# A change to a kernel

A Trainium2 kernel in raw Bass. Each change is traced through the code before it is run; then its result is given, and at the end why.

## The inputs

The reference program's inputs, by name, type and shape:

~~~text
x: float32 [50000, 128]
src: int32 [25000]
dst: int32 [25000]
edge_attr_64: float32 [25000, 64]
L0_gnn_W: float32 [128, 320]
L0_gnn_b: float32 [128]
L1_gnn_kernel: float32 [128, 128]
L1_gnn_kernel_attention: float32 [256, 1]
L2_gnn_W1l: float32 [128, 128]
L2_gnn_b1: float32 [128]
L2_gnn_W1r: float32 [128, 128]
L2_gnn_W2l: float32 [128, 128]
L2_gnn_b2: float32 [128]
L2_gnn_W2r: float32 [128, 128]
L3_gnn_qw: float32 [4, 128, 32]
L3_gnn_kw: float32 [4, 128, 32]
L3_gnn_ln_gamma: float32 [128]
L3_gnn_ln_beta: float32 [128]
L3_gnn_out_w: float32 [128, 128]
L3_gnn_out_b: float32 [128]
~~~

## The kernel

This version passes the check below. Parts that the changes do not touch are left out, as marked.

~~~python
import concourse.bass as bass
from concourse import mybir
from contextlib import ExitStack
P = 128
F = 128
FE = 64
N_NODES = 50000
N_EDGES = 25000
T = 196
FULL_P = N_EDGES // T
LAST_T = N_EDGES - FULL_P * T
SLOTS = P * T
J = 4
STEPS = T // J
DJ = 8
DENSE_FULL = N_NODES // (P * DJ)
# ... lines 17 to 22 stand in the diff
EPS = 1e-5
FAR = 1 << 20
PAD_NODE = 65535
LOW = 1e30
STEEP = 32.0
TIE = 11.0 / 128
# ... lines 29 to 35 stand in the diff
    def first_use(self):
        return isinstance(self.k, int) and self.k == 0
    def index(self):
        return 2 * self.k + self.b
class Back(Step):
    def index(self):
        return (2 * self.k + self.b) * -1 + (STEPS - 1)
def back(g):
    return Back(g.k, g.b)
def step(s):
    return Step(s // 2, s % 2, s % 4, s // 4)
class Signal:
    def __init__(self, sem, base, per):
        self.sem, self.base, self.per = sem, base, per
    def at(self, steps):
        return self.base + self.per * steps
class Ring:
    def __init__(self, sems, base, n, steps, dense=False):
        self.sems, self.base, self.n, self.dense = sems, base, n, dense
        self.end = [base[0] + 16 * n * ((steps + 1) // 2), base[1] + 16 * n * (steps // 2)]
        if dense:
            self.end[DENSE_FULL % 2] += 16 * n * (len(TAIL_PARTS) - 1)
def is_tail(g):
    return isinstance(g.k, int) and g.index() == DENSE_FULL
def parts(g):
    return TAIL_PARTS if is_tail(g) else ((0, P),)
class Quad:
    def __init__(self, sems, base, n, steps):
        self.sems, self.base, self.n = sems, base, n
        self.end = [base[q] + 16 * n * ((steps - q + 3) // 4) for q in range(4)]
def wait_quad(eng, quad, g):
    eng.wait_ge(quad.sems[g.q], 16 * quad.n * g.of4 + (quad.base[g.q] + 16 * quad.n))
def wait_done(eng, signal, g):
    eng.wait_ge(signal.sem, signal.per * g.index() + (signal.base + signal.per))
def wait_part(eng, signal, g, part):
    eng.wait_ge(signal.sem, signal.per * g.index() + (signal.base + part))
def wait_free(eng, signal, g):
    if not g.first_use():
        eng.wait_ge(signal.sem, signal.per * g.index() + (signal.base - signal.per))
    elif signal.base:
        eng.wait_ge(signal.sem, signal.base)
def wait_previous(eng, signal, g):
    if not (isinstance(g.k, int) and g.index() == 0 and signal.base == 0):
        eng.wait_ge(signal.sem, signal.per * g.index() + signal.base)
def wait_landed(eng, ring, g):
    if ring.dense and is_tail(g):
        eng.wait_ge(ring.sems[g.b], ring.end[g.b])
    else:
        eng.wait_ge(ring.sems[g.b], 16 * ring.n * g.k + (ring.base[g.b] + 16 * ring.n))
def wait_drained(eng, ring, g):
    if not g.first_use() or ring.base[g.b]:
        eng.wait_ge(ring.sems[g.b], 16 * ring.n * g.k + ring.base[g.b])
def wait_all(eng, ring):
    for b in range(2):
        eng.wait_ge(ring.sems[b], ring.end[b])
# ... lines 91 to 113 stand in the diff
        for lag, stage in stages:
            if 0 <= s - lag < STEPS:
                stage(step(s - lag))
def edges(*stages):
# ... lines 118 to 123 stand in the diff
    return (lag, stage, DENSE_STEPS)
def gnn_program(nc, x, src, dst, edge_attr, w0, b0, w_gat, att, w1l, b1, w1r, w2l, b2, w2r,
                qw, kw, gamma, beta, out_w, out_b, out):
    fp32 = mybir.dt.float32
    bf16 = mybir.dt.bfloat16
# ... lines 129 to 133 left out
    with ctx:
        def sb(name, shape, dt=fp32):
            return ctx.enter_context(nc.sbuf_tensor(name, shape, dt))
        def sem(name):
            return ctx.enter_context(nc.semaphore(name))
# ... lines 139 to 144 left out
        x1_table, x2_table, h1_table, x3_table = (table(f"{n}_table", SLOTS + N_NODES) for n in ("x1", "x2", "h1", "x3"))
        y_nodes = table("y_nodes", N_NODES)
# ... lines 147 to 158 left out
        def dense_p(g):
            return TAIL_P if is_tail(g) else P
        def node_rows(tab, base, g):
            pn = dense_p(g)
            rows = tab[bass.ds(g.index() * (P * DJ) + base, pn * DJ), :]
            return rows.rearrange("(p j) f -> p j f", p=pn)
# ... lines 165 to 230 left out
        node_in, node_sums, node_out, node_h1, node_y = (dense_ring(f"node_{n}", w) for n, w in (
# ... lines 232 to 240 left out
        gate = ring("gate")
# ... lines 242 to 244 left out
        same = [t[:, :, :, :].rearrange("p b j f -> p (b j f)").rearrange("p (j i) -> p j i", j=J) for t in (node_h1, node_y)]
# ... lines 246 to 249 left out
        earlier = sb("earlier", [P, (J - 1) * P + P])
        sums = ring("sums", ACC_W)
        key4 = sb("key4", [P, 2, 5, J])
        add_idx = sb("add_idx", [P, 2, J], i32)
        junk = sb("junk", [P, 2, J, F])
# ... lines 255 to 261 stand in the diff
        newton = sb("newton", [P, 2, 3, J + DJ])
        hit4 = sb("hit4", [P, 2, 2 * J])
        gaps = node_sums[:, :, :, :].rearrange("p b j f -> p (b j f)")[:, 0:2 * J * (T + 1)].rearrange("p (b j c) -> p b j c", b=2, j=J)
        src_row = node_h1[:, 0, :, :].rearrange("p j f -> p (j f)").rearrange("p (b e) -> p b e", b=2)
        past = same_bf[:, :, 0, :]
# ... lines 267 to 278 left out
        ea_tail = junk[0:LAST_T, 0, 0, 0:FE]
        fix_ready, dummies_zero = sem("fix_ready"), sem("dummies_zero")
        PER = {"accd": J, "spread": J, "dpe": 2, "dact": 2, "newton": 11}
        def norm(k, inverted=True):
            return [f"{k}_{n}" for n in ("bn", "ve", "rt", "nm")] + [f"{k}_rc"] * inverted
        LAYERS = {
            "nodes1": dict(front=["n_bn", "n_ve", "n_nm", "n_row"], rings=dict(n_in=1, n_out=1, n_zero=1), steps=DENSE_STEPS),
            "msg": dict(front=["probe", "dpe", "dact", "found", "tr_a", "cp_a", "tr_b", "cp_b", "tr_e", "cp_e", "mm", "sig", "msgd"],
                        back=["accd", "pre", "newd", "e_bn", "e_ve", "e_cn", "e_nm", "newton"],
                        rings=dict(gathered=J, eain=3, srow_in=1, dumped=1, stored=1), quads=dict(quad=J)),
            "gat": dict(front=["score", "e0", "e1", "e2", "expd", "msgd", "keyd", "bcd", "tr_a", "samed", "rep0", "rep1",
                               "rep2", "rep3", "mm", "cp_a", "mm2", "cp_b", "w_hi", "w_r1", "w_mid", "w_r2", "w_lo", "same_bf",
                               "spread"],
                        rings=dict(gathered=J, own=1), parts=dict(added=16 * J)),
            "x2": dict(front=["rcs", "rc0", "rc1", "pre", "newd"] + norm("e"), rings=dict(gathered=J, own=1, stored=1)),
            "nodes2": dict(front=["n_rcs", "n_rc0", "n_rc1", "n_pre", "x2tp", "x2tc", "h1p", "h1tc", "h1tp", "h1c", "yp", "y", "n_row"] + norm("n"),
# ... lines 295 to 301 stand in the diff
                         rings=dict(own=1, stored=1), quads=dict(quad=J)),
            "nodes4": dict(front=norm("n") + ["n_pre", "n_row"], rings=dict(n_in=1, n_out=1), steps=DENSE_STEPS),
            "att2": dict(front=["msgd"],
                         back=["accd", "rcp", "rcp2", "pre", "msg0", "tr_a", "cp_a", "mm", "pre2", "newd"]
                         + norm("n") + norm("a"),
                         rings=dict(qin=1, own=1, dumped=1, scattered=WJ), steps=WIDE_STEPS, per=dict(accd=WJ)),
        }
        sems, counts, flow = {}, {}, {}
        for layer, use in LAYERS.items():
            flow[layer] = {}
            steps = use.get("steps", STEPS)
            for kind, total in (("front", steps), ("back", steps + 1)):
                for n in use.get(kind, []):
                    if n not in sems:
                        sems[n], counts[n] = sem(n), 0
                    per = use.get("per", PER).get(n, 1)
                    flow[layer][n] = Signal(sems[n], counts[n], per)
                    counts[n] += per * total
# ... lines 320 to 326 stand in the diff
                    sems[n], counts[n] = sem4(n), [0, 0, 0, 0]
                flow[layer][n] = Quad(sems[n], counts[n], m, steps)
# ... lines 329 to 334 stand in the diff
        FIX, LAST_B = Step(STEPS // 2, STEPS % 2), (STEPS - 1) % 2
        WIDE_FIX, WIDE_LAST_B = Step(WIDE_STEPS // 2, WIDE_STEPS % 2), (WIDE_STEPS - 1) % 2
        own4 = [rows[:, b, :, :] for rows in (own_rows, own2_rows) for b in range(2)]
        src4 = [rows[:, b, :, :] for rows in (src_rows, sums) for b in range(2)]
        block = ctx.enter_context(nc.Block())
        def fours(ap, g):
            return ap[:, bass.ds(g.index() * J, J)]
# ... lines 342 to 346 left out
        def sevens(ap, g):
            return ap[:, bass.ds(g.index() * WJ, WJ)]
        def wide_rows(tab, width, g):
            v = tab[0:SLOTS, :].rearrange("(p t) f -> p t f", p=P)
            return v[:, bass.ds(g.index() * WJ, WJ), 0:width]
# ... lines 352 to 354 left out
        def _(sp):
# ... lines 356 to 360 left out
            for lo, hi in pieces:
                sp.dma_start(src_i[lo:hi, :], src_p[lo:hi]).then_inc(src_in, 16)
            sp.dma_start(src_i[FULL_P:P, 0:LAST_T], last_src).then_inc(src_in, 16)
            for lo, hi in pieces:
                sp.dma_start(dst_i[lo:hi, 1:T + 1], by_p[lo:hi]).then_inc(dst_in, 16)
            sp.dma_start(dst_i[FULL_P:P, 1:LAST_T + 1], last_dst).then_inc(dst_in, 16)
            for lo, hi in pieces:
                sp.dma_start(prev_i[lo + 1:hi + 1, :], by_p[lo:hi]).then_inc(dst_in, 16)
            with nc.allow_non_contiguous_dma(reason="one value a partition"):
                for lo, hi in ((0, 112), (112, FULL_P - 1)):
                    sp.dma_start(dst_i[lo:hi, T + 1:T + 2], by_p[lo + 1:hi + 1, 0:1]).then_inc(next_in, 16)
                sp.dma_start(dst_i[FULL_P - 1:FULL_P, T + 1:T + 2], last_dst[:, 0:1]).then_inc(next_in, 16)
# ... lines 373 to 388 left out
            sp.dma_start(ea_last[0:LAST_T, :], ea_tail).then_inc(tail_out, 16)
            sp.wait_ge(consts_made, 3)
            sp.dma_start(ea_last[LAST_T:T, :], zeros[0:T - LAST_T, 0:FE]).then_inc(tail_out, 16)
# ... lines 392 to 395 left out
            def dump_and_store(L, tab):
                def dump(g):
                    wait_done(sp, L["accd"], g)
                    sp.dma_start(acc_rows(g), acc[:, g.b, :, :]).then_inc(L["dumped"].sems[g.b], 16)
                def store(g):
                    wait_done(sp, L["newd"], g)
                    sp.dma_start(slot_rows(tab, g), new_rows[:, g.b, :, :]).then_inc(L["stored"].sems[g.b], 16)
                return dump, store
            def load_nodes(D, tab, base, used):
                def load(g):
                    wait_free(sp, D[used], g)
                    for lo, hi in parts(g):
                        sp.dma_start(node_in[lo:hi, g.b, :, :], node_rows(tab, base, g)[lo:hi]).then_inc(D["n_in"].sems[g.b], 16)
                return load
            def store_nodes(D, tab, base):
                def store(g):
                    wait_done(sp, D["n_row"], g)
                    for lo, hi in parts(g):
                        sp.dma_start(node_rows(tab, base, g)[lo:hi], node_out[lo:hi, g.b, :, :]).then_inc(D["n_out"].sems[g.b], 16)
                return store
            D = flow["nodes1"]
            def zero_sums(g):
                wait_drained(sp, D["n_zero"], g)
                sp.dma_start(sums_rows(g), zeros[:, :]).then_inc(D["n_zero"].sems[g.b], 16)
# ... lines 420 to 423 left out
            def load_src_row(g):
                wait_free(sp, L["probe"], g)
                settle(sp)
                sp.dma_start(src_row[:, g.b, :], src_line[bass.ds(g.index() * (J * P), J * P)].partition_broadcast(P))\
                    .then_inc(L["srow_in"].sems[g.b], 16)
            ea_v = edge_attr[0:cut, :].rearrange("(p t) f -> p (t f)", p=FULL_P)
            ea_end = ea_last.rearrange("(p t) f -> p (t f)", p=1)
            def load_ea(g):
                wait_free(sp, L["tr_e"], g)
                at = bass.ds(g.index() * (J * FE), J * FE)
                for lo, hi in ((0, 112), (112, FULL_P)):
                    sp.dma_start(ea_rows[lo:hi, g.b, :, :], ea_v[lo:hi, at]).then_inc(L["eain"].sems[g.b], 16)
                sp.dma_start(ea_rows[FULL_P:P, g.b, :, :], ea_end[:, at]).then_inc(L["eain"].sems[g.b], 16)
            dump, store = dump_and_store(L, x1_table)
            pipeline(sp, DENSE_FULL, edges((0, load_src_row), (0, load_ea)) + [nodes(0, load_nodes(D, x, 0, "n_row"))] + edges((2, dump), (3, store))
                     + [nodes(1, zero_sums), nodes(2, store_nodes(D, x1_table, SLOTS))])
            def load_own(L, signal, tab, to, ring):
                def load(g):
                    wait_free(sp, signal, g)
                    sp.dma_start(to[:, g.b, :, :], slot_rows(tab, g)).then_inc(ring.sems[g.b], 16)
# ... lines 444 to 447 left out
            def load_own_back(L, tab, to):
                def load(g):
                    wait_free(sp, L["spread"], g)
                    sp.dma_start(to[:, g.b, :, :], slot_rows(tab, back(g))).then_inc(L["own"].sems[g.b], 16)
                return load
            pipeline(sp, STEPS, edges((0, load_own_back(L, x1_table, own2_rows))))
            L, D = flow["x2"], flow["nodes2"]
            wait_all(sp, flow["nodes1"]["n_out"])
            sp.wait_ge(flow["gat"]["added"].sem, flow["gat"]["added"].at(STEPS))
            load_x1 = load_nodes(D, x1_table, SLOTS, "n_row")
            def load_x1_sums(g):
                wait_free(sp, D["n_pre"], g)
                for lo, hi in parts(g):
                    sp.dma_start(node_sums[lo:hi, g.b, :, :], node_rows(gat_sums, 0, g)[lo:hi]).then_inc(D["n_in"].sems[g.b], 16)
                load_x1(g)
            def store_h1(g):
                wait_done(sp, D["h1c"], g)
# ... lines 465 to 484 stand in the diff
            dump, store = dump_and_store(L, x3_table)
            h1_own = load_own(L, L["tr_b"], h1_table, own_rows, L["own"])
            x2_own = load_own(L, L["pre"], x2_table, own2_rows, L["own2"])
            def both(g):
                h1_own(g)
                x2_own(g)
# ... lines 491 to 496 stand in the diff
                wait_done(sp, L["newd"], g)
                sp.dma_start(slot_rows(q_rows, back(g)), new_rows[:, g.b, :, :]).then_inc(L["stored"].sems[g.b], 16)
            pipeline(sp, DENSE_FULL, edges((0, load_own_back(L, x3_table, own_rows))) + [nodes(0, load_nodes(D, x3_table, SLOTS, "n_row"))]
                     + edges((2, store_q)) + [nodes(2, store_nodes(D, out, 0))])
            L = flow["att2"]
            wait_all(sp, flow["att1"]["stored"])
            def load_q(g):
                wait_free(sp, L["msgd"], g)
                sp.dma_start(node_in[:, g.b, 0:WJ, :], wide_rows(q_rows, F, g)).then_inc(L["qin"].sems[g.b], 16)
            def dump_wide(g):
                wait_done(sp, L["accd"], g)
                sp.dma_start(wide_rows(acc_dump, ACC_W, g), wide_acc[g.b][:, 0:WJ, :]).then_inc(L["dumped"].sems[g.b], 16)
            def load_x3(g):
                wait_free(sp, L["pre2"], g)
                sp.dma_start(wide_own[g.b][:, 0:WJ, :], wide_rows(x3_table, F, g)).then_inc(L["own"].sems[g.b], 16)
            pipeline(sp, WIDE_STEPS, wide_edges((0, load_q), (1, dump_wide), (1, load_x3)))
# ... lines 513 to 515 left out
        def _(pool):
# ... lines 517 to 548 left out
            def gather(L, g, indices, tab, to, width=F):
                settle(pool)
                for j in range(J):
                    g_.indirect_dma_start(
                        out=to[:, g.b, j, 0:width], out_offset=None, in_=tab,
                        in_offset=bass.IndirectOffsetOnAxis(ap=indices(j), axis=0)).then_inc(L["gathered"].sems[g.b], 16)
            def gather4(L, g, indices, tab, to4, used):
                if g.index() >= 4:
                    pool.wait_ge(L[used].sem, L[used].at(g.index() - 3))
                for j in range(J):
                    g_.indirect_dma_start(
                        out=to4[g.q][:, j, 0:F], out_offset=None, in_=tab,
                        in_offset=bass.IndirectOffsetOnAxis(ap=indices(j), axis=0)).then_inc(L["quad"].sems[g.q], 16)
# ... lines 562 to 572 left out
            def fix_scatter(L, tab, idx, rows, n, out_ring="stored", made=new_rows[:, FIX.b, 0, :], steps=STEPS):
                wait_all(pool, L[out_ring])
                pool.wait_ge(L["newd"].sem, L["newd"].at(steps + 1))
# ... lines 576 to 591 left out
            wait_all(pool, flow["nodes1"]["n_out"])
# ... lines 593 to 598 left out
            def add_sums(g):
                wait_done(pool, G["cp_b"], g)
                wait_done(pool, G["rep2"], g)
                if not (isinstance(g.k, int) and g.index() == 0):
                    pool.wait_ge(G["added"].sem, G["added"].per * g.index())
# ... lines 604 to 621 left out
            wait_all(pool, flow["nodes2"]["n_out"])
            unrolled(pool, (0, gather_sources(L, x2_table[:, :])))
            n = fix_gather(L, fix_read, x2_table[:, :])
            fix_scatter(L, h1_table[:, :], fix_write, SLOTS, n)
            L = flow["sage2"]
            wait_all(pool, flow["nodes2"]["n_h1"])
            unrolled(pool, (0, gather_sources(L, h1_table[:, :])))
            n = fix_gather(L, fix_read, h1_table[:, :], x2_table[:, :])
# ... lines 630 to 635 stand in the diff
            L = flow["att2"]
            wait_all(pool, flow["nodes4"]["n_out"])
            def scatter_rows(g):
                wait_done(pool, L["newd"], g)
                settle(pool)
                for j in range(WJ):
                    t = g.index() * WJ + j
                    g_.indirect_dma_start(
                        out=out[:, :], out_offset=bass.IndirectOffsetOnAxis(ap=out_index[:, t:t + 1], axis=0),
                        in_=wide_new[:, g.b, j, :], in_offset=None,
                        bounds_check=N_NODES - 1, oob_is_err=False).then_inc(L["scattered"].sems[g.b], 16)
            for s in range(WIDE_STEPS):
                scatter_rows(step(s))
            n = fix_gather(L, fix_read, x3_table[:, :])
            fix_scatter(L, out[:, :], fix_out, N_NODES, n, "scattered", wide_new[:, WIDE_FIX.b, 0, :], WIDE_STEPS)
        @block.tensor
        def _(pe):
# ... lines 653 to 686 left out
            def carry(L, width, used, steps=STEPS, last=acc[:, LAST_B, J - 1, :]):
                pe.wait_ge(L["accd"].sem, L["accd"].at(steps))
                pe.wait_ge(used.sem, used.at(steps))
# ... lines 690 to 714 left out
            def probe(h):
                def make(g):
                    wait_done(pe, L["probe"], g)
                    wait_part(pe, L["dact"], g, h)
                    for i in range(2):
                        out_c, t = slice(i * (T + 1), (i + 1) * (T + 1)), 2 * h + i
                        lhs = past[:, g.b, t * P:(t + 1) * P]
                        te.matmul(ps[2][1][:, out_c], lhs, rise_hi[:, :], start=True, stop=False)
                        last = te.matmul(ps[2][1][:, out_c], lhs, rise_lo[:, :], start=False, stop=True)
                    last.then_inc(L["dpe"].sem, 1)
# ... lines 725 to 776 left out
            def nodes_y(g):
# ... lines 778 to 891 left out
        def _(act):
            sc = nc.scalar
            act.wait_ge(cols_in, 16 * 5)
            sc.activation(sbeta_col, beta_col, ACT.Silu).then_inc(act_prep, 1)
            def roots(L, k):
                def root(g, jn=None):
                    pn, jn = dense_p(g) if k == "n" else P, jn or (J if k == "e" else DJ)
                    wait_done(act, L[f"{k}_ve"], g)
                    at = NORM[k][1][0:pn, g.b, 0:jn]
                    sc.activation(at, at, ACT.Sqrt).then_inc(L[f"{k}_rt"].sem, 1)
                return root
            def normed_rows(L, k, rows, to, made, out_ring=None, used=(), root_of=None):
                def make(g, jn=None):
                    pn, jn = dense_p(g) if k == "n" else P, jn or (J if k == "e" else DJ)
                    root = root_of(g) if root_of else NORM[k][1][:, g.b, :]
                    if out_ring:
                        wait_drained(act, L[out_ring], g)
                    for signal in used:
                        wait_free(act, L[signal], g)
                    wait_done(act, L[f"{k}_nm"], g)
                    for j in range(jn):
                        last = sc.activation(to[0:pn, g.b, j, :], rows[0:pn, g.b, j, 0:F], ACT.Identity,
                                             bias=NORM[k][2][0:pn, g.b, j:j + 1], scale=root[0:pn, j:j + 1])
                    last.then_inc(L[made].sem, 1)
                return make
            def copy_out(L, g, bank, to, produced, copied, free, jn=J):
                wait_done(act, L[produced], g)
                wait_free(act, L[free], g)
                sc.activation(to[:, g.b, 0:jn * F], ps[bank][g.b][:, 0:jn * F], ACT.Copy).then_inc(L[copied].sem, 1)
            L = flow["msg"]
            def copy_ends(g):
# ... lines 923 to 925 left out
                sc.activation(t_e[0:FE, g.b, :], ps[2][0][0:FE, :], ACT.Copy).then_inc(L["cp_e"].sem, 1)
# ... lines 927 to 931 left out
            def count_past(h):
                def make(g):
                    if h == 0:
                        wait_free(act, L["found"], g)
                    wait_part(act, L["dpe"], g, h + 1)
                    for i in range(2):
                        j, at = 2 * h + i, i * (T + 1)
                        sc.activation(gaps[:, g.b, j, 0:T], ps[2][1][:, at:at + T], ACT.Tanh, bias=one_of(srcb, g, j), scale=-STEEP,
                                      accum_out=hit4[:, g.b, j:j + 1])
                    sc.activation(hit4[:, g.b, J + 2 * h:J + 2 * h + 2], ps[2][1][:, T:2 * T + 2:T + 1], ACT.Copy).then_inc(L["dact"].sem, 1)
# ... lines 942 to 949 left out
            def exp_scores(g):
# ... lines 951 to 953 left out
                sc.activation(edge4[:, g.b, 4, :], edge4[:, g.b, 3, :], ACT.Exp).then_inc(L["expd"].sem, 1)
# ... lines 955 to 967 left out
            def gat_copy_sums(g):
                wait_done(act, L["mm"], g)
                wait_free(act, L["mm2"], g)
                sc.activation(t_c[:, g.b, :], ps[2][g.b][:, :], ACT.Copy).then_inc(L["cp_a"].sem, 1)
            def gat_copy_projected(g):
                if not g.first_use():
                    act.wait_ge(L["added"].sem, L["added"].per * (g.index() - 1))
# ... lines 975 to 988 left out
            def nodes_copy_x2t(g):
                wait_done(act, D["x2tp"], g)
                wait_free(act, D["h1p"], g)
                for h, c in banks:
                    last = sc.activation(node_x2t[:, g.b, c], ps[0][h][:, :], ACT.Copy)
                last.then_inc(D["x2tc"].sem, 1)
            def nodes_relu(g):
                wait_done(act, D["h1p"], g)
                wait_free(act, D["h1tp"], g)
                for h, c in banks:
                    last = sc.activation(node_h1t[:, g.b, c], ps[1][h][:, :], ACT.Relu, bias=b1_col)
                last.then_inc(D["h1tc"].sem, 1)
            def nodes_copy_h1(g):
                pn = dense_p(g)
                wait_done(act, D["h1tp"], g)
                wait_drained(act, D["n_h1"], g)
                for h, _ in banks:
# ... lines 1006 to 1016 stand in the diff
                copy_out(L, g, 1, t_b, "tr_b", "cp_b", "mm", jn)
            def sage_relu(g, jn=J):
                wait_done(act, L["mm"], g)
                wait_free(act, L["mm2"], g)
                sc.activation(t_c[:, g.b, 0:jn * F], ps[2][g.b][:, 0:jn * F], ACT.Relu, bias=b1_col).then_inc(L["cp_c"].sem, 1)
            def h1_rows(g, jn=J):
                wait_done(act, L["mm2"], g)
                wait_drained(act, L["stored"], g)
# ... lines 1025 to 1033 stand in the diff
            L = flow["sage2"]
            new_x3, root = normed_rows(L, "e", pre, new_rows, "newd", "stored"), roots(L, "e")
            pipeline(act, STEPS, edges((3, new_x3), (2, root), (0, sage_copies)))
            sage_copies(FIX, 1)
            root(FIX, 1)
# ... lines 1039 to 1043 left out
            def queries_keys_out(g):
# ... lines 1045 to 1047 left out
                if g.first_use():
                    act.wait_ge(opened, 4)
                sc.activation(new_rows[:, g.b, :, :].rearrange("p j f -> p (j f)"), ps[2][g.b][:, :], ACT.Copy)\
                    .then_inc(L["newd"].sem, 1)
                wait_done(act, L["mm2"], g)
                sc.activation(gate[:, g.b, :, :].rearrange("p j f -> p (j f)"), ps[3][g.b][:, :], ACT.Copy,
                              scale=float(HID) ** -0.5).then_inc(L["cp_c"].sem, 1)
# ... lines 1055 to 1061 left out
            wait_all(act, flow["nodes4"]["n_out"])
            def silu(g, jn=WJ):
                wait_done(act, L["tr_a"], g)
                wait_free(act, L["mm"], g)
                for lo in range(0, jn, J):
                    n = min(J, jn - lo) * F
                    last = sc.activation(wide_t[g.b][:, lo * F:lo * F + n], ps[g.b][lo // J][:, 0:n], ACT.Silu,
                                         bias=beta_col, scale=gamma_col)
# ... lines 1070 to 1084 left out
        def _(dve):
# ... lines 1086 to 1091 left out
            first, last_ = d[:, 1:2], d[:, T:T + 1]
# ... lines 1093 to 1143 left out
            def stats(L, k, g, rows, pn, n):
                wait_free(dve, L[f"{k}_nm"], g)
                for j in range(0, n, 2):
                    last = v.bn_stats(NORM[k][0][0:pn, g.b, j:j + 2, :].rearrange("p j c -> p (j c)"),
                                      rows[0:pn, g.b, j:j + 2, 0:F].rearrange("p j f -> p f j"))
                last.then_inc(L[f"{k}_bn"].sem, 1)
            def variances(L, k, g, pn, n, root):
                wait_done(dve, L[f"{k}_bn"], g)
                v.tensor_scalar(root[0:pn, 0:n], NORM[k][0][0:pn, g.b, 0:n, 2], 1.0 / F, EPS, ALU.mult, ALU.add).then_inc(L[f"{k}_ve"].sem, 1)
# ... lines 1153 to 1157 left out
            def shift_of(L, k, g, pn, n, root):
                v.scalar_tensor_tensor(NORM[k][2][0:pn, g.b, 0:n], NORM[k][0][0:pn, g.b, 0:n, 1], -1.0, root, ALU.mult, ALU.mult)\
                    .then_inc(L[f"{k}_nm"].sem, 1)
# ... lines 1161 to 1163 left out
            def shifts(L, k, only_canon=False):
                def make(g, jn=None):
                    pn, jn = dense_p(g) if k == "n" else P, jn or (J if k == "e" else DJ)
                    at = NORM[k][1][0:pn, g.b, 0:jn]
                    wait_done(dve, L[f"{k}_rt"], g)
                    v.reciprocal(at, at).then_inc(L[f"{k}_rc"].sem, 1)
                    wait_done(dve, L[f"{k}_rc"], g)
                    if only_canon:
                        canon_only(L, g, at, jn)
                    shift_of(L, k, g, pn, jn, at)
                return make
            def node_moments(D):
                def make(g):
                    wait_landed(dve, D["n_in"], g)
                    wait_free(dve, D["n_row"], g)
                    moments((D, "n", g, node_in, dense_p(g), DJ))
                return make
# ... lines 1181 to 1294 left out
            def bias_parts(i, parts):
                def make(g):
                    for j in range(J):
                        last = v.scalar_tensor_tensor(parts[:, j, :], bias_lo[:, i, :], ident[0:3, 2:3], bias_mid[:, i, :], ALU.mult, ALU.add)
                    link(last)
# ... lines 1300 to 1396 left out
            def add_indices(g):
                if not g.first_use():
                    dve.wait_ge(L["added"].sem, L["added"].per * (g.index() - 1))
                wait_done(dve, L["rep3"], g)
                v.tensor_tensor(add_idx[:, g.b, :], key4[:, g.b, 4, :], dummy_rows[:, :], ALU.add).then_inc(L["rep2"].sem, 1)
            def weight_part(i):
                def make(g):
                    if i == 0:
                        wait_done(dve, L["expd"], g)
                        wait_free(dve, L["mm"], g)
                    if i:
                        wait_done(dve, L[("w_r1", "w_r2")[i - 1]], g)
                    left = w_left[:, g.b, i - 1, :] if i else edge4[:, g.b, 4, :]
                    v.tensor_copy(w_parts[:, g.b, i, :], left).then_inc(L[("w_hi", "w_mid", "w_lo")[i]].sem, 1)
                return make
            def weight_rest(i):
                def make(g):
                    wait_done(dve, L[("w_hi", "w_mid")[i]], g)
                    left = w_left[:, g.b, i - 1, :] if i else edge4[:, g.b, 4, :]
                    v.tensor_tensor(w_left[:, g.b, i, :], left, w_parts[:, g.b, i, :], ALU.subtract).then_inc(L[("w_r1", "w_r2")[i]].sem, 1)
# ... lines 1417 to 1423 left out
            def add_means(*works):
                for M, (rcs, rc0, rc1, made), g, rows, row_sums, recips, to, pn, jn in works:
                    v.tensor_reduce(recips[0:pn, g.b, 0, 0:jn], row_sums[0:pn, g.b, 0:jn, F:F + 3], axis=AX, op=ALU.add)\
                        .then_inc(M[rcs].sem, 1)
                for M, (rcs, rc0, rc1, made), g, rows, row_sums, recips, to, pn, jn in works:
                    wait_done(dve, M[rcs], g)
                    at = recips[0:pn, g.b, 0, 0:jn]
                    v.tensor_scalar_max(at, at, 1e-30).then_inc(M[rc0].sem, 1)
                for M, (rcs, rc0, rc1, made), g, rows, row_sums, recips, to, pn, jn in works:
                    wait_done(dve, M[rc0], g)
                    v.reciprocal(recips[0:pn, g.b, 1, 0:jn], recips[0:pn, g.b, 0, 0:jn]).then_inc(M[rc1].sem, 1)
                for M, (rcs, rc0, rc1, made), g, rows, row_sums, recips, to, pn, jn in works:
                    wait_done(dve, M[rc1], g)
# ... lines 1437 to 1439 left out
                    last.then_inc(M[made].sem, 1)
                for M, (rcs, rc0, rc1, made), g, *_ in works:
                    wait_done(dve, M[made], g)
            def make_x2(g):
                sums_works, norm_works = [], []
                if not (isinstance(g.k, int) and g.index() >= DENSE_STEPS):
                    wait_landed(dve, D["n_in"], g)
                    wait_free(dve, D["n_row"], g)
                    sums_works.append((D, ("n_rcs", "n_rc0", "n_rc1", "n_pre"), g, node_in, node_sums, node_recip, node_in, dense_p(g), DJ))
                    norm_works.append((D, "n", g, node_in, dense_p(g), DJ))
# ... lines 1450 to 1452 left out
                sums_works.append((L, ("rcs", "rc0", "rc1", "pre"), g, own_rows, sums, edge4, pre, P, J))
                norm_works.append((L, "e", g, pre, P, J))
                add_means(*sums_works)
                moments(*norm_works)
# ... lines 1457 to 1470 stand in the diff
            def means(g, jn=J):
                wait_done(dve, L["accd"], g)
                v.reciprocal(edge4[:, g.b, 5, 0:jn], acc[:, g.b, 0:jn, F]).then_inc(L["rcp"].sem, 1)
                wait_free(dve, L["tr_a"], g)
# ... lines 1475 to 1478 left out
            def sums_and_means(g):
                plain_sums(g)
                means(g)
            v.memset(sums[:, :, :, F:F + 1], 1.0).then_inc(ones_set, 1)
# ... lines 1483 to 1490 stand in the diff
            def x3_sums(g, jn=J):
                if g is not FIX:
                    wait_landed(dve, L["own2"], g)
                own = fix_own[:, 1, :] if g is FIX else own2_rows[:, g.b, :, :].rearrange("p j f -> p (j f)")
# ... lines 1495 to 1501 left out
            x3_shifts = shifts(L, "e", True)
# ... lines 1503 to 1505 left out
            pipeline(dve, STEPS, edges((3, x3_shifts), (0, sources_landed), run[0], (2, x3_sums), run[1], (2, x3_moments), run[2], run[3],
                                       (0, means)), per=4)
# ... lines 1508 to 1516 left out
            def products(g):
# ... lines 1518 to 1520 left out
                v.tensor_tensor(pre[:, g.b, :, :], new_rows[:, g.b, :, :], gate[:, g.b, :, :], ALU.mult).then_inc(L["pre"].sem, 1)
# ... lines 1522 to 1525 left out
            def nodes_x3_more(g):
                pn = dense_p(g)
                wait_landed(dve, D["n_in"], g)
                v.tensor_tensor(node_in[0:pn, g.b, :, :], node_in[0:pn, g.b, :, :],
                                local3_bc[0:pn, None, :].to_broadcast([pn, DJ, F]), ALU.add).then_inc(D["n_pre"].sem, 1)
            def nodes_x3_moments(g):
                pn = dense_p(g)
                wait_done(dve, D["n_pre"], g)
                wait_free(dve, D["n_row"], g)
                moments((D, "n", g, node_in, pn, DJ))
            def node_inverses(g):
                at = NORM["n"][1][0:dense_p(g), g.b, :]
                wait_done(dve, D["n_rt"], g)
                v.reciprocal(at, at).then_inc(D["n_rc"].sem, 1)
# ... lines 1540 to 1564 left out
            for i, pen in ((0, in_first), (2, slot)):
                for h in range(HEADS):
                    made = v.scalar_tensor_tensor(seg_max[:, :, h], pen[:, :], max_extra[:, i, h:h + 1], seg_max[:, :, h], ALU.add, ALU.max)
                link(made)
            for lo, hi in ((0, EARLY_EXP), (EARLY_EXP, T)):
                v.tensor_tensor(tmp_a[:, lo:hi, :], alpha[:, lo:hi, :], seg_max[:, lo:hi, :], ALU.subtract).then_inc(max_at, 1)
            dve.wait_ge(exp_made, 1)
            L = flow["att2"]
            def attended_rows(g):
# ... lines 1574 to 1581 left out
                v.tensor_copy(node_sums[:, g.b, 0:WJ, F:ACC_W], a).then_inc(L["msgd"].sem, 1)
# ... lines 1583 to 1616 left out
            def x4_half(lo):
                def add(g):
# ... lines 1619 to 1623 left out
                    made = v.tensor_tensor(node_y[:, g.b, lo:lo + n, :].rearrange("p j f -> p (j f)"), ps[2 + g.b][lo // J][:, 0:n * F],
# ... lines 1625 to 1628 left out
            def x4_pair(j):
                def make(g):
                    if j == 0:
                        wait_done(dve, L["pre2"], g)
                        wait_free(dve, L["a_nm"], g)
                    made = v.bn_stats(NORM["a"][0][:, g.b, j:j + 2, :].rearrange("p j c -> p (j c)"),
                                      node_y[:, g.b, j:j + 2, :].rearrange("p j f -> p f j"))
                    if j == DJ - 2:
                        made.then_inc(L["a_bn"].sem, 1)
# ... lines 1638 to 1640 left out
            def inverses(k):
                def make(g):
                    at = NORM[k][1][:, g.b, 0:DJ]
                    wait_done(dve, L[f"{k}_rt"], g)
                    v.reciprocal(at, at).then_inc(L[f"{k}_rc"].sem, 1)
                return make
            def shift_only(k):
                def make(g):
                    wait_done(dve, L[f"{k}_rc"], g)
                    shift_of(L, k, g, P, DJ, NORM[k][1][:, g.b, 0:DJ])
# ... lines 1651 to 1684 left out
~~~

## The check

Each version is built for the chip and then run in the instruction-level simulator with its race detector on. The run must end, and the outputs must be finite and agree with the reference within bounds. A version can fail by a data race, a semaphore race, a deadlock, NaN or inf, wrong values, a read of memory that it has not written, or a refusal by the build. The simulator fills memory that was never written with NaN and refuses most reads of bytes that still belong to an earlier tile. The race detector takes semaphore waits and drains, with what follows from them, as order. Queue order serves between TensorE's matmuls and transposes, except in the row-tile case below; on another engine it does not order a compute instruction's write after an earlier compute instruction's read, whatever the distance. It also counts as data races, when nothing orders them, two engines on one PSUM bank and 32-partition quadrant, reads included; two matmuls from different row tiles of one tiling mode into one bank and quadrant; and two Pool instructions in which different Q7 cores both read or both write the same 16 partitions, the cores being counted from each operand's start partition. A wait on an engine's compute instruction covers its earlier compute instructions. Most reads of SBUF or PSUM bytes last written under another tensor's name are refused, padding included.

## Change 1, to the kernel above

~~~diff
--- before.py
+++ after.py
@@ -17,6 +17,7 @@
 TAIL_P = (N_NODES - DENSE_FULL * P * DJ) // DJ
 DENSE_STEPS = DENSE_FULL + 1
 WJ = 7
+ODD_STEPS, EVEN_STEPS = DENSE_STEPS // 2, DENSE_STEPS // 2 + 1
 WIDE_STEPS = T // WJ
 TAIL_PARTS = ((0, TAIL_P // 16 * 16), (TAIL_P // 16 * 16, TAIL_P))
 HEADS, HID = 4, 32
@@ -29,7 +30,7 @@
 TIE_PART = 0.0040701
 HALF_UP = 1.5 * (1 << 23)
 MAGIC = 1597463007.0
-assert FULL_P == P - 1 and 0 < LAST_T < T and T % J == 0 and T % WJ == 0 and DENSE_FULL * P * DJ + TAIL_P * DJ == N_NODES
+assert DENSE_FULL % 2 == 0 and FULL_P == P - 1 and 0 < LAST_T < T and T % J == 0 and T % WJ == 0 and DENSE_FULL * P * DJ + TAIL_P * DJ == N_NODES
 class Step:
     def __init__(self, k, b, q=0, of4=0):
         self.k, self.b, self.q, self.of4 = k, b, q, of4
@@ -91,23 +92,29 @@
 def settle(eng):
     eng.nop(nofuse=True)
 def pipeline(eng, looped, stages, per=2):
-    longest = max(lag for lag, _, _ in stages)
+    longest = max(lag for lag, *_ in stages)
     def at(s):
-        for lag, stage, count in stages:
-            if 0 <= s - lag < count:
-                stage(step(s - lag))
+        for lag, stage, count, *half in stages:
+            t = s - lag
+            if half and t >= 0 and t % 2 == 0 and t // 2 < count:
+                stage(step(t // 2))
+            elif not half and 0 <= t < count:
+                stage(step(t))
     first = (longest + 3) // 2 * 2 if per == 2 else (longest + 5) // 4 * 4
     loops = (looped - first) // per
     for s in range(first):
         at(s)
     with eng.Fori(0, loops) as i:
         for h in range(per):
-            for lag, stage, count in stages:
+            for lag, stage, count, *half in stages:
                 if lag + count <= first:
                     continue
                 t = first + h - lag
-                stage(Step(i * (per // 2) + t // 2, t % 2, t % 4, i + t // 4))
-    for s in range(first + per * loops, max(lag + count for lag, _, count in stages)):
+                if not half:
+                    stage(Step(i * (per // 2) + t // 2, t % 2, t % 4, i + t // 4))
+                elif t % 2 == 0:
+                    stage(Step(i + t // 4, t // 2 % 2))
+    for s in range(first + per * loops, max(lag + count * (2 if half else 1) for lag, _, count, *half in stages)):
         at(s)
 def unrolled(eng, *stages):
     for s in range(max(lag for lag, _ in stages) + STEPS):
@@ -118,6 +125,19 @@
     return [(lag, stage, STEPS) for lag, stage in stages]
 def wide_edges(*stages):
     return [(lag, stage, WIDE_STEPS) for lag, stage in stages]
+class Odd(Step):
+    def index(self):
+        return (2 * self.k + self.b) * 2 + 1
+class Even(Step):
+    def index(self):
+        return self.k
+def odd_nodes(lag, stage):
+    return (lag, stage, ODD_STEPS, True)
+def even_only(stage):
+    def make(g):
+        if g.b == 0:
+            stage(g, Even(g.k, 0))
+    return make
 def once(lag, stage):
     return (lag, stage, 1)
 def nodes(lag, stage):
@@ -255,7 +275,7 @@
         t_a, t_b, t_c = (sb(n, [P, 2, J * F]) for n in ("t_a", "t_b", "t_c"))
         t_e = sb("t_e", [FE + 1, 2, J * P])
         NORM = {k: (sb(f"{k}_stats", [P, 2, n, 3]), sb(f"{k}_root", [P, 2, n]),
-                    sb(f"{k}_shift", [P, 2, n])) for k, n in (("e", J), ("a", DJ), ("n", DJ))}
+                    sb(f"{k}_shift", [P, 2, n])) for k, n in (("e", J), ("a", DJ), ("n", DJ), ("m", DJ))}
         edge4 = sb("edge4", [P, 2, 6, J])
         wide_recip = sb("wide_recip", [P, 2, DJ, HEADS])
         both_root = sb("both_root", [P, 2, J + DJ])
@@ -295,7 +315,8 @@
                            rings=dict(n_in=2, n_out=1, n_h1=1, n_y=1), steps=DENSE_STEPS),
             "sage1": dict(back=["accd", "rcp", "msgd", "tr_a", "cp_a", "tr_b", "cp_b", "mm", "cp_c", "mm2", "newd"],
                           rings=dict(own=1, dumped=1, stored=1), quads=dict(quad=J)),
-            "nodes3": dict(front=norm("n") + ["n_row"], rings=dict(n_in=1, n_out=1), steps=DENSE_STEPS),
+            "even3": dict(front=norm("m") + ["m_row"], rings={}, steps=EVEN_STEPS),
+            "nodes3": dict(front=norm("n") + ["n_row"], rings=dict(n_in=1, n_out=1), steps=ODD_STEPS),
             "sage2": dict(back=["accd", "rcp", "msgd", "tr_a", "cp_a", "tr_b", "cp_b", "mm", "pre", "newd", "e_cn"] + norm("e"),
                           rings=dict(own=1, own2=1, dumped=1, stored=1), quads=dict(quad=J)),
             "att1": dict(front=["spread", "tr_a", "cp_a", "tr_b", "cp_b", "mm", "mm2", "newd", "cp_c", "pre", "score"],
@@ -320,7 +341,7 @@
             for n, m in use["rings"].items():
                 if n not in sems:
                     sems[n], counts[n] = sem2(n), [0, 0]
-                flow[layer][n] = Ring(sems[n], counts[n], m, steps, n in ("n_in", "n_out", "n_h1", "n_y"))
+                flow[layer][n] = Ring(sems[n], counts[n], m, steps, n in ("n_in", "n_out", "n_h1", "n_y") and steps == DENSE_STEPS)
                 counts[n] = flow[layer][n].end
             for n, m in use.get("quads", {}).items():
                 if n not in sems:
@@ -329,6 +350,10 @@
                 counts[n] = flow[layer][n].end
             for n, per in use.get("parts", {}).items():
                 flow[layer][n] = Signal(sem(n), 0, per)
+        flow["nodes2"]["n_y"].end[0] = 0
+        even3_out = sem("even3_out")
+        EVEN3_STORED = 16 * (EVEN_STEPS - 1 + len(TAIL_PARTS))
+        x3_even = gate[:, :, :, :].rearrange("p b j f -> p (b j) f")
         LAYER_NO = {n: i for i, n in enumerate(("msg", "sage1", "sage2", "att2"))}
         EARLY_EXP = 4 * WJ
         FIX_OWN_AT = (16, 32, 64, 80)
@@ -465,20 +490,31 @@
                 for lo, hi in parts(g):
                     sp.dma_start(node_rows(h1_table, SLOTS, g)[lo:hi], node_h1[lo:hi, g.b, :, :]).then_inc(D["n_h1"].sems[g.b], 16)
             def store_y(g):
+                if g.b == 0:
+                    return
                 wait_done(sp, D["y"], g)
                 for lo, hi in parts(g):
                     sp.dma_start(node_rows(y_nodes, 0, g)[lo:hi], node_y[lo:hi, g.b, :, :]).then_inc(D["n_y"].sems[g.b], 16)
+            def store_even_x3(g, e):
+                wait_done(sp, flow["even3"]["m_row"], e)
+                for lo, hi in parts(g):
+                    sp.dma_start(node_rows(x3_table, SLOTS, g)[lo:hi], x3_even[lo:hi]).then_inc(even3_out, 16)
             _, store = dump_and_store(L, x2_table)
-            pipeline(sp, DENSE_FULL, [nodes(5, store_h1), nodes(5, store_y), nodes(3, store_nodes(D, x2_table, SLOTS))]
+            pipeline(sp, DENSE_FULL, [nodes(6, even_only(store_even_x3)), nodes(5, store_h1), nodes(5, store_y), nodes(3, store_nodes(D, x2_table, SLOTS))]
                      + edges((3, store), (0, load_own(L, L["pre"], x1_table, own_rows, L["own"]))) + [nodes(0, load_x1_sums)])
             L, D = flow["sage1"], flow["nodes3"]
             wait_all(sp, flow["x2"]["stored"])
             wait_all(sp, flow["nodes2"]["n_out"])
             wait_all(sp, flow["nodes2"]["n_y"])
             dump, store = dump_and_store(L, h1_table)
+            def load_odd_y(g):
+                wait_free(sp, D["n_row"], g)
+                sp.dma_start(node_in[:, g.b, :, :], node_rows(y_nodes, 0, Odd(g.k, g.b))).then_inc(D["n_in"].sems[g.b], 16)
+            def store_odd_x3(g):
+                wait_done(sp, D["n_row"], g)
+                sp.dma_start(node_rows(x3_table, SLOTS, Odd(g.k, g.b)), node_out[:, g.b, :, :]).then_inc(D["n_out"].sems[g.b], 16)
             pipeline(sp, DENSE_FULL, edges((0, load_own(L, L["tr_b"], x2_table, own_rows, L["own"])))
-                     + [nodes(0, load_nodes(D, y_nodes, 0, "n_row"))] + edges((1, dump))
-                     + [nodes(2, store_nodes(D, x3_table, SLOTS))] + edges((3, store)))
+                     + [odd_nodes(0, load_odd_y)] + edges((1, dump)) + [odd_nodes(2, store_odd_x3)] + edges((3, store)), per=4)
             L = flow["sage2"]
             wait_all(sp, flow["sage1"]["stored"])
             sp.wait_ge(fix_out_sem, 16 * 2)
@@ -491,6 +527,7 @@
             pipeline(sp, STEPS, edges((0, both), (1, dump), (4, store)))
             L, D = flow["att1"], flow["nodes4"]
             wait_all(sp, flow["nodes3"]["n_out"])
+            sp.wait_ge(even3_out, EVEN3_STORED)
             wait_all(sp, flow["sage2"]["stored"])
             sp.wait_ge(fix_out_sem, 16 * 3)
             def store_q(g):
@@ -630,6 +667,7 @@
             fix_scatter(L, x3_table[:, :], fix_write, SLOTS, n)
             L = flow["att1"]
             wait_all(pool, flow["nodes3"]["n_out"])
+            pool.wait_ge(even3_out, EVEN3_STORED)
             def gather_x3(g):
                 gather4(L, g, lambda j: at_tile(row_i, back(g), j), x3_table[:, :], src4, "tr_a")
             unrolled(pool, (0, gather_x3))
@@ -1006,11 +1044,25 @@
                     last = sc.activation(node_h1[0:pn, g.b, h * J:(h + 1) * J, :].rearrange("p j f -> p (j f)"),
                                          ps[2][h][0:pn, :], ACT.Copy)
                 last.then_inc(D["h1c"].sem, 1)
+            M = flow["even3"]
+            def even_root(g, e):
+                wait_done(act, M["m_ve"], e)
+                at = NORM["m"][1][0:dense_p(g), 0, :]
+                sc.activation(at, at, ACT.Sqrt).then_inc(M["m_rt"].sem, 1)
+            def even_x3(g, e):
+                pn = dense_p(g)
+                if not e.first_use():
+                    act.wait_ge(even3_out, 16 * e.k)
+                wait_done(act, M["m_nm"], e)
+                for j in range(DJ):
+                    last = sc.activation(x3_even[0:pn, j, :], node_y[0:pn, 0, j, :], ACT.Identity,
+                                         bias=NORM["m"][2][0:pn, 0, j:j + 1], scale=NORM["m"][1][0:pn, 0, j:j + 1])
+                last.then_inc(M["m_row"].sem, 1)
             pipeline(act, DENSE_FULL, [
-                nodes(3, nodes_copy_x2t), nodes(4, nodes_copy_h1), nodes(3, nodes_relu),
+                nodes(3, nodes_copy_x2t), nodes(5, even_only(even_root)), nodes(4, nodes_copy_h1), nodes(3, nodes_relu),
                 nodes(2, normed_rows(D, "n", node_in, node_out, "n_row", "n_out", ("x2tp", "y")))]
                 + edges((2, normed_rows(L, "e", pre, new_rows, "newd", "stored")))
-                + [nodes(1, roots(D, "n"))] + edges((1, roots(L, "e"))))
+                + [nodes(5, even_only(even_x3)), nodes(1, roots(D, "n"))] + edges((1, roots(L, "e"))))
             L = flow["sage1"]
             def sage_copies(g, jn=J):
                 copy_out(L, g, 0, t_a, "tr_a", "cp_a", "mm", jn)
@@ -1025,9 +1077,9 @@
                 sc.activation(new_rows[:, g.b, 0:jn, :].rearrange("p j f -> p (j f)"), ps[3][g.b][:, 0:jn * F], ACT.Copy)\
                     .then_inc(L["newd"].sem, 1)
             D = flow["nodes3"]
-            pipeline(act, DENSE_FULL, [nodes(1, roots(D, "n"))] + edges((2, h1_rows))
-                     + [nodes(1, normed_rows(D, "n", node_in, node_out, "n_row", "n_out"))]
-                     + edges((1, sage_relu), (0, sage_copies)))
+            pipeline(act, DENSE_FULL, [odd_nodes(1, roots(D, "n"))] + edges((2, h1_rows))
+                     + [odd_nodes(1, normed_rows(D, "n", node_in, node_out, "n_row", "n_out"))]
+                     + edges((1, sage_relu), (0, sage_copies)), per=4)
             sage_copies(FIX, 1)
             sage_relu(FIX, 1)
             h1_rows(FIX, 1)
@@ -1457,14 +1509,30 @@
             def nodes_y(g):
                 pn = dense_p(g)
                 wait_done(dve, D["yp"], g)
-                wait_drained(dve, D["n_y"], g)
+                if g.b:
+                    wait_drained(dve, D["n_y"], g)
+                else:
+                    wait_previous(dve, flow["even3"]["m_row"], Even(g.k, 0))
                 for h in range(2):
                     rows = slice(h * J, (h + 1) * J)
                     last = v.tensor_tensor(node_y[0:pn, g.b, rows, :].rearrange("p j f -> p (j f)"), ps[3][h][0:pn, :],
                                            node_out[0:pn, g.b, rows, :].rearrange("p j f -> p (j f)"), ALU.add)
                 last.then_inc(D["y"].sem, 1)
-            pipeline(dve, DENSE_FULL, [nodes(2, shifts(D, "n"))] + edges((2, shifts(L, "e"))) + [nodes(4, nodes_y)]
-                     + edges((1, make_x2)))
+            M = flow["even3"]
+            def even_shifts(g, e):
+                pn, at = dense_p(g), NORM["m"][1][0:dense_p(g), 0, :]
+                wait_done(dve, M["m_rt"], e)
+                v.reciprocal(at, at).then_inc(M["m_rc"].sem, 1)
+                wait_done(dve, M["m_rc"], e)
+                shift_of(M, "m", e, pn, DJ, at)
+            def even_moments(g, e):
+                pn = dense_p(g)
+                wait_done(dve, D["y"], g)
+                wait_previous(dve, M["m_row"], e)
+                stats(M, "m", e, node_y, pn, DJ)
+                variances(M, "m", e, pn, DJ, NORM["m"][1][:, 0, :])
+            pipeline(dve, DENSE_FULL, [nodes(2, shifts(D, "n"))] + edges((2, shifts(L, "e"))) + [nodes(5, even_only(even_shifts))]
+                     + [nodes(4, nodes_y), nodes(4, even_only(even_moments))] + edges((1, make_x2)))
             def plain_sums(g):
                 wait_quad(dve, L["quad"], g)
                 running_sums(L, g, None, F + 1, src4)
@@ -1483,8 +1551,8 @@
             dve.wait_ge(ones_set, 1)
             L = flow["sage1"]
             D = flow["nodes3"]
-            pipeline(dve, DENSE_FULL, edges((0, plain_sums)) + [nodes(1, shifts(D, "n"))] + edges((0, means))
-                     + [nodes(0, node_moments(D))], per=4)
+            pipeline(dve, DENSE_FULL, edges((0, plain_sums)) + [odd_nodes(1, shifts(D, "n"))] + edges((0, means))
+                     + [odd_nodes(0, node_moments(D))], per=4)
             fix_sums(L, F + 1, 2)
             means(FIX, 1)
             L = flow["sage2"]
~~~

### Trace

1. The diff, hunk by hunk.
- Constants: ODD_STEPS and EVEN_STEPS, plus an assert on parity.
- `pipeline`: optional half-rate stages. New `Odd`, `Even`, `odd_nodes`, `even_only`.
- NORM gains "m" buffers.
- LAYERS: "even3" is added and "nodes3" drops to ODD_STEPS. `Ring` dense flag also asks for the step count.
- `n_y.end[0] = 0`, new semaphore `even3_out`, new view `x3_even` of `gate`.
- SP: `store_y` only odd, `store_even_x3`, odd loads and stores of nodes3, an extra wait before att1. Pool: the same extra wait.
- ACT: `even_root`, `even_x3`, odd stages with per=4. DVE: `nodes_y` waits, `even_shifts`, `even_moments`, odd stages.

2. Numbers. P*DJ = 1024, DENSE_FULL = 48, TAIL_P = 106, TAIL_PARTS = (0,96),(96,106), DENSE_STEPS = 49, ODD_STEPS = 24, EVEN_STEPS = 25. Even dense steps are 0, 2 .. 48 with the tail at 48. Odd ones are 1 .. 47 and never the tail, so the new assert holds (48 % 2 == 0).

3. Does the half-rate loop visit each odd index once? For nodes3 on ACT, the longest lag is 2, first = 7//4*4 = 4, loops = 11, covering s = 4..47. Lag 1 in the prologue: s=1 gives 0, s=3 gives 1. Loop: t = 3,4,5,6; t=4 gives `Step(i+1, 0)`, index 2i+2; t=6 gives `Step(i+1, 1)`, index 2i+3. At i=10 these are 22 and 23. At s=49, t//2 = 24 is not below 24. On SP first = 8 and loops = 10; lag 2 has t=6 giving index 2i+3 and t=8 giving 2i+4, ending at 22, and s=48 gives t=46, index 23. Every index occurs once. Full-rate stages use `i * 2 + t // 2`, `t % 4` and `i + t // 4`, so q stays right.

4. Rows of the odd steps. `Odd.index()` = (2k+b)*2+1, from 1 to 47, so `node_rows` takes full 1024-row blocks. The stages on DVE and ACT get a plain Step with index 0..23, so `is_tail` never fires and `dense_p` is 128.

5. Ring ends for nodes3: n=1, steps=24, giving +16*12 on each side and no tail term, because `steps == DENSE_STEPS` is false. SP issues 12 loads and 12 stores a side. The other dense rings keep steps 49. The counts of n_bn and n_row rise by 24, which agrees with 24 calls, and nodes4 starts from that base.

6. `n_y`: only odd steps store now, 24 stores on sems[1]. `end[1]` = 16*24. `end[0]` is set to 0 and nothing increments sems[0], so `wait_all` there waits for 0, which holds at once. `nodes_y` for odd g waits 16*k on sems[1], which is k earlier stores. That fits.

7. Is node_y slot 0 safe without a store wait? Its readers are now `stats` on DVE and `even_x3` on ACT. The next write waits `wait_previous(... m_row, Even(g.k, 0))`, m_row >= k, which is the end of even step k-1. At g=2 the value is 1. ACT's m_row follows its wait on m_nm, a later DVE instruction than the stats reads. Both readers are covered.

8. NORM["m"] has a single used slot, and `stats` only does `wait_free` on m_nm, which is k-1 and would be too weak for one slot. The line before it, `wait_previous(dve, M["m_row"], e)`, asks for k. That orders the old shift, root and stats reads before the new bn_stats and variance writes. The chain goes on m_bn, m_ve, m_rt, m_rc, m_nm, each waited on by its consumer. The Trainium skill's page on VectorE says its drain does not make a same-engine read-after-write safe; here `wait_done` on m_bn, m_rt and m_rc stands in each such gap.

9. `x3_even`: one buffer. `even_x3` waits `even3_out` >= 16*e.k; the earlier k stores give 16 each, and each store waits for its m_row, so only one is in flight and no other DMA can fill that count. The skill's DMA page warns of two in-flight DMAs sharing a semaphore; this applies only to the two tail parts, which are awaited at the total: EVEN3_STORED = 16*(24+2) = 416 against 24 stores plus 2 parts. Equal.

10. Who else touches `gate` between nodes2 and att1? The printed writer in att1 is `queries_keys_out` on ACT, which follows PE work on rows that SP loads after `sp.wait_ge(even3_out, ...)`, or Pool gathers after its own wait. Uses in msg lie before, and ACT has by then waited on later DVE and PE instructions. The body of `means` (1475-1478) and the x2 phase lines are left out, so a use there cannot be seen.

11. Deadlock in nodes2? Take an even g, say 20.
- DVE step 24: `nodes_y(20)` waits m_row(18), made in ACT step 23; then `even_moments(20)`.
- ACT step 25: `even_root(20)` comes second and waits only on m_ve from DVE step 24.
- DVE step 25: `even_shifts(20)` precedes `nodes_y(21)`; it waits on that root.
- ACT step 25: `normed_rows(23)` waits y(21) from DVE step 25, which is after a root already issued. `even_x3(20)` then waits m_nm(20), DVE step 25, and the store of 18, SP step 24.
- SP step 24: that store waits m_row(18), ACT step 23. SP step 24's loads serve DVE step 25's `make_x2(24)`.
No cycle arises. PE's unchanged stages (left out) need y of an earlier DVE step only. The tail, s=48..54, repeats this with k=24: wait 384, met by 24 stores.

12. Deadlock in nodes3? moments(m) is DVE step 2m, the root is ACT step 2m+1 (first stage), the shift is DVE step 2m+1, the rows are ACT step 2m+1, and the store is SP step 2m+2. The load of m waits n_row(m-2), ACT step 2m-3. All run backward in time.

13. Values. Even x3 comes from the same fp32 y, the same `variances`, sqrt, reciprocal and shift as the table trip gave. Tail rows 0..105 use `dense_p(g)` with g, not e, in all four even stages. x3_table rows are complete: 25 even and 24 odd blocks. SP and Pool both wait `even3_out` and `n_out` before reading.

14. Legality and space. `(b j)` of `gate` merges adjacent dimensions, 8 x 128 elements. All operands are SBUF tensors on DVE and ACT. NORM "m" adds 192+64+64 = 320 bytes a partition. Seven semaphores are added; the printed names come to well below 256, the number on the core, of which some are reserved.

15. Weighing. No fault was found in the printed lines. The riskiest access is the reuse of single-buffered `gate` as `x3_even`, closed by `act.wait_ge(even3_out, 16 * e.k)` within the phase and by `sp.wait_ge(even3_out, EVEN3_STORED)` before att1. What is left is an unseen use of `gate` in x2 or sage. The forecast is a pass.

Verdict before the run: it passes the check (chance of passing: 80 in 100).

### Result

The version passed the check. It also gave the right result on a Trainium2 chip.

## Why change 1 passed

A near version deadlocked:

~~~text
DeadlockException: Deadlock detected!
simulate(): machine quiescent with 44 timeline(s) still parked — deadlock:
  core 0 I-10205: parked on SemWait { wait: SyncWait { sync_type: semaphore, id: 214, ant_name: Some("y"), wait_mode: sem_ge_imm, wait_value: Some(2), wait_reg: None }, receive_overhead_ns: 4 }
  core 0 I-14123: parked on SemWait { wait: SyncWait { sync_type: semaphore, id: 225, ant_name: Some("m_rt"), wait_mode: sem_ge_imm, wait_value: Some(1), wait_reg: None }, receive_overhead_ns: 7 }
  core 0 I-4292: parked on SemWait { wait: SyncWait { sync_type: semaphore, id: 154, ant_name: Some("pre"), wait_mode: sem_ge_imm, wait_value: Some(55), wait_reg: None }, receive_overhead_ns: 8 }
[cut]
~~~

From that version to this one:

~~~diff
--- before.py
+++ after.py
@@ -1060,8 +1060,8 @@
                 last.then_inc(M["m_row"].sem, 1)
             pipeline(act, DENSE_FULL, [
-                nodes(3, nodes_copy_x2t), nodes(4, nodes_copy_h1), nodes(3, nodes_relu),
+                nodes(3, nodes_copy_x2t), nodes(5, even_only(even_root)), nodes(4, nodes_copy_h1), nodes(3, nodes_relu),
                 nodes(2, normed_rows(D, "n", node_in, node_out, "n_row", "n_out", ("x2tp", "y")))]
                 + edges((2, normed_rows(L, "e", pre, new_rows, "newd", "stored")))
-                + [nodes(5, even_only(even_root)), nodes(5, even_only(even_x3)), nodes(1, roots(D, "n"))] + edges((1, roots(L, "e"))))
+                + [nodes(5, even_only(even_x3)), nodes(1, roots(D, "n"))] + edges((1, roots(L, "e"))))
             L = flow["sage1"]
             def sage_copies(g, jn=J):
~~~

The change could most easily have broken through a wait cycle between ScalarE and VectorE. In `pipeline` step 5, VectorE runs `even_shifts` for dense step 0, which waits for `m_rt` >= 1, and only then `nodes_y` for dense step 1, which brings `y` to 2. In the same step ScalarE runs `normed_rows` for dense step 3. Its `used` list holds "y", so `wait_free` asks for `y` >= 3 - 1 = 2.

In this version `nodes(5, even_only(even_root))` stands ahead of that stage. It needs only `m_ve`, made in VectorE step 4, so the root is issued before the wait on `y`.

The near version listed `even_root` after `normed_rows`. ScalarE then stood at `y` >= 2 while VectorE stood at `m_rt` >= 1. The message shows just these two: I-10205 on "y" with value 2 and I-14123 on "m_rt" with value 1. The wait on "pre" for 55 is likely a follower: x2's base is 50, and `make_x2` for index 4 comes after the stuck stages.

The deciding rule is that an engine cannot pass its own earlier wait. The stage lists give the order, the Trainium skill's PSUM page calls both queues strict FIFO, and the message confirms the pair.

The trace in hindsight. The forecast was right. Step 11 decided it: it put `even_root(20)` second on ScalarE, ahead of `normed_rows(23)` with its wait on y(21), and `even_shifts(20)` ahead of `nodes_y(21)`. With 0, 3 and 1 for 20, 23 and 21, this is the near version's cycle with its one bad order removed. 

Step 10 rested on left-out uses of `gate`, and step 11 on left-out TensorE stages. Step 14's "well below 256" was a guess from printed names; the near run gives "m_rt" id 225. The pass settles these doubts for the build and the checks that ran. The separate chip result shows a right output there.

To carry over. When a change adds a two-engine round trip to software-pipelined stage lists, check within each step that the stage answering the other engine stands ahead of any stage waiting for what that engine produces later in the same step.
